# A change to a kernel

A Trainium2 kernel in raw Bass. Each change is traced through the code before it is run; then its result is given, and at the end why.

## The inputs

From the reference program:

~~~python
kernel_name = 'mk_gnn_resnorm_d2_gnn_r8_6a9ec3'
~~~

The reference program's inputs, by name, type and shape:

~~~text
x: float32 [6250, 128]
src: int32 [100000]
dst: int32 [100000]
edge_attr_2: float32 [100000, 2]
edge_attr_8: float32 [100000, 8]
L0_gnn_Wq: float32 [128, 128]
L0_gnn_bq: float32 [128]
L0_gnn_Wk: float32 [128, 128]
L0_gnn_bk: float32 [128]
L0_gnn_Wv: float32 [128, 128]
L0_gnn_bv: float32 [128]
L0_gnn_Wo: float32 [128, 128]
L0_gnn_bo: float32 [128]
L1_gnn_eW1: float32 [258, 128]
L1_gnn_eb1: float32 [128]
L1_gnn_eW2: float32 [128, 128]
L1_gnn_eb2: float32 [128]
L1_gnn_nW1: float32 [256, 128]
L1_gnn_nb1: float32 [128]
L1_gnn_nW2: float32 [128, 128]
L1_gnn_nb2: float32 [128]
~~~

## The kernel

This version passes the check below. Parts that the changes do not touch are left out, as marked.

~~~python
from contextlib import ExitStack
import concourse.bass as bass
from concourse import mybir
ALU = mybir.AluOpType
ACT = mybir.ActivationFunctionType
AX_X = mybir.AxisListType.X
F32 = mybir.dt.float32
BF16 = mybir.dt.bfloat16
I32 = mybir.dt.int32
P = 128
N = 6250
E = 100000
F = 128
H = 8
D = F // H
NW = -(-N // P)
NP = NW * P
LAST = N - (NW - 1) * P
ET = 784
LASTE = E - (P - 1) * ET
G = 4
NT = -(-(E // P + NW) // (2 * G)) * 2 * G
SLOTS = NT * P
PAIRS = NT // (2 * G)
R = 16
C_ATTR, C_DST, C_SL, C_ID = 8, 10, 11, 12
WC = NW + 1
# ... lines 28 to 30 left out
LINE = CT * P
# ... lines 32 to 37 left out
PG = 8
IT = ET // PG
RF = NT // 16
class Ctx:
    pass
def semaphores(nc, stack, names):
    return [stack.enter_context(nc.semaphore(n)) for n in names.split()]
# ... lines 45 to 48 left out
    def enter_context(self, context):
        got = super().enter_context(context)
        self.taken.append(got)
        return got
def wait_count(eng, sem, count):
    if not isinstance(count, int) or count > 0:
        eng.wait_ge(sem, count)
def constants(c):
# ... lines 57 to 62 stand in the diff
    c.ones = sb("ones", [P, P], BF16)
    c.win = {"src": sb("win_src", [1, NT], I32)}
# ... lines 65 to 68 left out
    (s_set, s_lane) = semaphores(nc, c.sems, "const_set lane_number")
    with ExitStack() as t:
        ii = t.enter_context(nc.sbuf_tensor("iota_int", [P, P], I32))
        li = t.enter_context(nc.sbuf_tensor("lane_int", [P, 1], I32))
        lf = t.enter_context(nc.sbuf_tensor("lane_float", [P, 1], F32))
        with nc.Block() as block:
            @block.gpsimd
            def _(pool):
# ... lines 77 to 83 left out
                pool.wait_ge(s_lane, 1)
                pool.tensor_copy(lf[:, :], li[:, :]).then_inc(s_lane, 1)
                pool.wait_ge(s_lane, 2)
# ... lines 87 to 92 stand in the diff
                pool.affine_select(out=c.tri[:, :], in_=c.tri[:, :], compare_op=ALU.is_gt, fill=0.0, base=0,
                                   pattern=[[1, P]], channel_multiplier=-1)
            @block.scalar
            def _(act):
                act.wait_ge(s_lane, 2)
                act.activation(c.mark[:, :], lf[:, :], ACT.Exp, scale=-MARK)
                act.activation(c.unmark[:, :], lf[:, :], ACT.Exp, scale=MARK)
def split_table(c, name):
    nc = c.nc
    s_part, s_rest = semaphores(nc, c.sems, f"{name}_part {name}_rest")
    with nc.Block() as block:
        @block.vector
        def _(dve):
            for j in range(3):
                dve.tensor_copy(c.tab[:, j, :], c.work[:, :]).then_inc(s_part, 1)
                if j < 2:
                    dve.wait_ge(s_part, j + 1)
# ... lines 110 to 115 stand in the diff
    c.s_rfill, c.s_azero = semaphores(nc, c.stack, "records_filled sums_zeroed")
    s_zero, s_rcopy = semaphores(nc, c.sems, "fill_zeroed record_parts")
    e.s_in, e.s_tail = semaphores(nc, c.stack, "edges_in tails_set")
    tail = slice(P - 32, P)
    with nc.Block() as block:
        @block.gpsimd
        def _(pool):
# ... lines 123 to 132 left out
            pool.memset(e.rec[:, :, C_ID + 1:R], 0.0).then_inc(s_rcopy, 1)
        @block.sync
# ... lines 135 to 154 stand in the diff
            dve.tensor_scalar(e.tmpi[:, :], e.ids["src"][:, :], 7, None, ALU.arith_shift_right).then_inc(s_win, 1)
            dve.wait_ge(s_win, 1)
            dve.tensor_copy(e.hi[:, :], e.tmpi[:, :]).then_inc(s_win, 1)
# ... lines 158 to 175 stand in the diff
            step(i, b)
    with eng.Fori(2, IT // 2 - 2) as i:
        for b in range(2):
            step(i, b)
    for i in range(IT // 2 - 2, IT // 2 + lag):
        for b in range(2):
            step(i, b)
def pair_at(i, b, by):
    n = b + by
    at = i + n // 2
# ... lines 186 to 203 stand in the diff
        hist = sb("hist", [P, NW], F32)
        cnti = sb("cnti", [P, NW], I32)
# ... lines 206 to 213 left out
        ps_c = t.enter_context(nc.psum_tensor("ps_count", [P, 512], F32))
        ps_n = t.enter_context(nc.psum_tensor("ps_nodes", [P, 512], F32))
        ps_e = t.enter_context(nc.psum_tensor("ps_ends", [P, 512], F32))
# ... lines 217 to 232 stand in the diff
                pool.tensor_copy(tio[:, :], tii[:, :]).then_inc(s_io, 1)
# ... lines 234 to 263 stand in the diff
                    ins.then_inc(s_step, 1)
                    dve.wait_ge(s_step, steps[0])
                dve.wait_ge(s_mm, IT + 1)
# ... lines 267 to 271 left out
                step(dve.tensor_tensor_scan(ends[:, :], onef[:, 0:NW], til[:, :], 0.0, ALU.mult, ALU.add))
                step(dve.tensor_tensor(til[:, :], ends[:, :], til[:, :], ALU.subtract))
# ... lines 274 to 280 stand in the diff
                for j in range(2):
                    dve.wait_ge(s_row, j + 1)
                    dve.tensor_scalar(c.win["src"][0:1, j * HT:(j + 1) * HT], ps_w[j][0:1, 0:HT], float(NW - 1), None,
# ... lines 284 to 298 stand in the diff
                pe.matmul(ps_c[:, 0:WC], c.ones[:, :], zero[:, 0:WC], start=False, stop=True).then_inc(s_mm, 1)
                pe.wait_ge(s_cnt, 1)
                pe.matmul(ps_n[:, 0:NW], onef[:, :], hist[:, :], start=True, stop=True)
# ... lines 302 to 308 left out
def place_and_project(c, e, a):
# ... lines 310 to 313 left out
     s_line, s_idx, s_rec) = semaphores(nc, c.sems, names)
    s_sent = semaphores(nc, c.stack, "records_sent0 records_sent1")
    (s_turn,) = semaphores(nc, c.sems, "scatter_turn")
    (s_x, s_kout, s_w, s_one, s_mm, s_qv, s_k, s_qp, s_qr, s_ptab, s_first) = semaphores(
# ... lines 318 to 325 stand in the diff
        kept = sb("place_table", [P, 2, PG, WC], F32)
        own = sb("place_masked", [P, PG, WC], F32)
# ... lines 328 to 332 left out
        lane = sb("slot_lane_f", [P, PG], F32)
        line = sb("slot_line_f", [P, PG], F32)
        idx = sb("row_idx", [P, 2, PG], I32)
        out = sb("rec_out", [P, 2, PG, R], F32)
        w = sb("w_qkv", [P, 3 * F], F32)
        bias = sb("b_qkv", [1, 3 * F], F32)
# ... lines 339 to 344 left out
        pst = t.enter_context(nc.psum_tensor("ps_place_t", [P, PG * P], BF16))
        psg = t.enter_context(nc.psum_tensor("ps_gram", [P, PG * P], F32))
        pss = [t.enter_context(nc.psum_tensor(f"ps_slots{b}", [P, 512], F32)) for b in range(2)]
        pstab = t.enter_context(nc.psum_tensor("ps_table", [P, 512], F32))
        psx = t.enter_context(nc.psum_tensor("ps_qkv", [P, 512], F32))
        slots = [pss[b][:, 0:PG * WC].rearrange("p (k w) -> p k w", w=WC) for b in range(2)]
        with nc.Block() as block:
# ... lines 352 to 371 left out
            @block.vector
            def _(dve):
# ... lines 374 to 385 stand in the diff
                    dve.wait_ge(s_gram, g + 1)
                    for n in range(2):
# ... lines 388 to 403 left out
                def tables(win):
                    dve.wait_ge(s_qp, 3 * win + 3)
                    dve.sem_inc(s_ptab, 1)
                    dve.tensor_copy(c.tab[:, :, bass.ds(win * F, F)], qp[:, :, 0:F])
                    dve.tensor_copy(c.vtab[:, :, bass.ds(win * F, F)], qp[:, :, F:2 * F])
                def finish(i, b):
# ... lines 410 to 416 stand in the diff
                    dve.tensor_reduce(slot[:, :], own[:, :, :], AX_X, ALU.add).then_inc(s_red, 1)
                    if win is not None:
# ... lines 419 to 492 left out
            def _(pe):
# ... lines 494 to 496 left out
                def project(win):
# ... lines 498 to 501 left out
                    pe.matmul(psx[:, 0:3 * F], xt[:, :], w[:, :], start=False, stop=True).then_inc(s_mm, 1)
                def turn(i, b):
                    g = 2 * i + b
# ... lines 505 to 511 stand in the diff
                    pe.wait_ge(s_lt, 2 * g + 1)
# ... lines 513 to 516 left out
                def count(i, b, k):
                    g = 2 * i + b
# ... lines 519 to 525 stand in the diff
                    if k == 0:
                        pe.wait_ge(s_gm, g + 1)
# ... lines 528 to 534 stand in the diff
                    here = pair_at(i, b, 0)[2]
# ... lines 536 to 565 left out
NG = NT // G
RING = 4
def each_group(eng, step, lead=0, lag=0, groups=NG, rings=1):
    for g in range(-lead, rings * RING):
        step(g, g % RING)
    with eng.Fori(rings, groups // RING - 1) as i:
        for r in range(RING):
            step(RING * i + r, r)
    for g in range(groups - RING, groups + lag):
        step(g, g % RING)
def group_at(g, r, by, groups=NG):
    there = not isinstance(g, int) or 0 <= g + by < groups
    return g + by, (r + by) % RING, there
def ring_count(g, r, each):
    return (g - r + RING) * (each // RING)
# ... lines 581 to 591 left out
        def _(sp):
            sp.dma_start(c.rec[:, :, :].rearrange("p t r -> p (t r)"), c.rec_dram[:, :]).then_inc(s_r, 16)
            sp.wait_ge(s_r, 16)
# ... lines 595 to 601 left out
    s_turn, s_init = semaphores(nc, c.sems, "sc_gather_turn sc_init")
    GH = G * H
    with ExitStack() as t:
        sb = lambda n, s, d: t.enter_context(nc.sbuf_tensor(n, s, d))
        oh = sb("sc_oh", [P, 2, G, P], BF16)
        oht = sb("sc_oht", [P, 2, G, P], BF16)
        idx = sb("sc_idx", [P, RING, G], I32)
# ... lines 609 to 614 left out
        pst = t.enter_context(nc.psum_tensor("ps_oht", [P, 1024], BF16))
# ... lines 616 to 677 left out
                def one_hots(g, r):
                    act.wait_ge(s_tr, g + 1)
                    wait_count(act, s_q, g - 1)
                    act.activation(oht[:, r % 2].rearrange("p k n -> p (k n)"), pst[:, 0:G * P],
                                   ACT.Copy).then_inc(s_oht, 1)
# ... lines 683 to 732 left out
def softmax(c):
    nc = c.nc
    names = ("sm_step sm_masks sm_cols sm_shifted sm_heads sm_spread sm_less sm_exp sm_sum sm_weight sm_turned sm_kept")
    (s_step, s_mask, s_col, s_shift, s_head, s_spread, s_less, s_exp, s_sum, s_weight, s_tr, s_kept) = semaphores(
        nc, c.sems, names)
# ... lines 738 to 740 left out
    with ExitStack() as t:
        sb = lambda n, s, d: t.enter_context(nc.sbuf_tensor(n, s, d))
# ... lines 743 to 757 left out
        ps_h = t.enter_context(nc.psum_tensor("ps_heads", [P, 512], F32))
        ps_c = t.enter_context(nc.psum_tensor("ps_carry", [P, 512], F32))
        pst = [t.enter_context(nc.psum_tensor(f"ps_weight{b}", [P, 512], F32)) for b in range(2)]
# ... lines 761 to 848 left out
            def _(act):
                for q in range(QUARTERS):
                    qs = slice(q * QL, (q + 1) * QL)
                    act.wait_ge(s_less, q + 1)
                    act.activation(s[:, qs], s[:, qs], ACT.Exp).then_inc(s_exp, 1)
                for n in range(TG):
                    act.wait_ge(s_tr, n + 1)
                    act.activation(s[:, n * 512:(n + 1) * 512], pst[n % 2][:, :], ACT.Copy).then_inc(s_kept, 1)
# ... lines 857 to 882 left out
    (s_oh, s_tr, s_oht, s_v, s_dst, s_away, s_row, s_same, s_con, s_mrg, s_first, s_pick, s_idx, s_out) = semaphores(
        nc, c.sems, names)
    s_sent = semaphores(nc, c.stack, "we_sent0 we_sent1 we_sent2 we_sent3")
    s_turn, s_added, s_pad = semaphores(nc, c.sems, "we_scatter_turn we_sum_free we_padded")
    CP = 256
    with ExitStack() as t:
        sb = lambda n, s, d: t.enter_context(nc.sbuf_tensor(n, s, d))
        oh = sb("we_oh", [P, 2, G, P], BF16)
        oht = sb("we_oht", [P, 2, G, P], BF16)
# ... lines 892 to 896 left out
        idx = sb("we_idx", [P, RING, G], I32)
        con = sb("we_rows", [P, 2, G, F + 1], F32)
        rows = sb("we_merged_rows", [P, RING, G, F + 1], F32)
        pst = t.enter_context(nc.psum_tensor("ps_we_oht", [P, 1024], BF16))
# ... lines 901 to 954 left out
                def index(g, r):
                    b = r % 2
                    dve.wait_ge(s_pick, g + 1)
                    for k in range(G):
                        wait_count(dve, s_sent[k], 16 * (g - RING + 1))
                    dve.tensor_scalar(idx[:, r, :], pick[:, b, :], c.trash[:, 0:1], None, ALU.add).then_inc(s_idx, 1)
# ... lines 961 to 1029 left out
    s_add, s_tr, s_out = semaphores(nc, c.sems, "co_added co_turned co_sums")
    s_in = semaphores(nc, c.sems, "co_in0 co_in1")
    with ExitStack() as t:
        sb = lambda n, s, d: t.enter_context(nc.sbuf_tensor(n, s, d))
# ... lines 1034 to 1039 left out
            def _(sp):
                def load(g, b):
                    wait_count(sp, s_add, 3 * (g - 1))
                    for n in range(ACC):
                        sp.dma_start(cin[:, b, n, 0:batch_size(g), :],
                                     batch_rows(c.acc_dram[n], g)).then_inc(s_in[b], 16)
                each_batch(sp, load)
# ... lines 1047 to 1059 left out
            def _(pe):
                def turn(g, b):
                    pe.wait_ge(s_add, 3 * g + 3)
                    wait_count(pe, s_out, g - 1)
                    for k in range(batch_size(g)):
                        ins = pe.transpose(ps[b][:, k * P:(k + 1) * P], tot[:, b, k * F:(k + 1) * F], c.ident[:, :])
                    ins.then_inc(s_tr, 1)
                each_batch(pe, turn)
            @block.scalar
            def _(act):
                def leave(g, b):
                    m = batch_size(g) * P
                    act.wait_ge(s_tr, g + 1)
                    act.activation(c.vals[:, bass.ds(g * BW * P, m)], ps[b][:, 0:m], ACT.Copy).then_inc(s_out, 1)
                each_batch(act, leave)
# ... lines 1075 to 1077 left out
def each_batch(eng, step, lead=0, lag=0):
# ... lines 1079 to 1091 left out
    for by, work in works:
# ... lines 1093 to 1100 left out
    s_w, s_set, s_turn, s_acc, s_o, s_res = semaphores(nc, c.sems, "ap_in ap_set ap_turn ap_acc ap_o ap_res")
    s_x = semaphores(nc, c.sems, "ap_x_in0 ap_x_in1")
    with ExitStack() as t:
        sb = lambda n, s, d: t.enter_context(nc.sbuf_tensor(n, s, d))
# ... lines 1105 to 1109 left out
        pso = [t.enter_context(nc.psum_tensor(f"ps_o{b}", [P, 512], F32)) for b in range(2)]
        with nc.Block() as block:
            @block.gpsimd
            def _(pool):
                pool.memset(one[:, :], 1.0).then_inc(s_set, 1)
                pool.memset(xr[:, :, :, :], 0.0).then_inc(s_set, 1)
# ... lines 1116 to 1128 left out
            def _(act):
                def sums_in(g, b):
                    n = batch_size(g) * P
                    wait_count(act, s_o, g - 1)
                    act.sem_inc(s_turn, 1)
                    act.activation(accs[:, b, 0:n], c.vals[:, bass.ds(g * BW * P, n)], ACT.Copy).then_inc(s_acc, 1)
                each_batch(act, sums_in)
# ... lines 1136 to 1150 left out
            def _(dve):
                def add(g, b):
                    m = batch_size(g)
                    dve.wait_ge(s_x[b], batch_count(g, b))
                    dve.wait_ge(s_o, g + 1)
                    dve.tensor_tensor(c.work[:, bass.ds(g * BW * F, m * F)], pso[b][:, 0:m * F],
                                      xr[:, b, 0:m, :].rearrange("p w f -> p (w f)"), ALU.add).then_inc(s_res, 1)
                each_batch(dve, add)
# ... lines 1159 to 1163 left out
    (s_eps, s_sum, s_mean, s_cen, s_sq, s_var, s_std, s_rstd, s_norm, s_out) = semaphores(
        nc, c.sems, " ".join(f"{name}_{n}" for n in "eps sum mean centred square var std rstd normed out".split()))
    with ExitStack() as t:
        sb = lambda n, s, d: t.enter_context(nc.sbuf_tensor(name + n, s, d))
# ... lines 1168 to 1177 left out
            def _(pool):
                pool.memset(eps[:, :], EPS).then_inc(s_eps, 1)
# ... lines 1180 to 1236 left out
    s_w, s_set, s_turn, s_dturn, s_xs, s_tr, s_x1t, s_x1tab, s_ab, s_a, s_b = semaphores(
        nc, c.sems, "ei_in ei_set ei_turn ei_dve_turn ei_rows ei_turned ei_x1t ei_x1_table ei_ab ei_a ei_b")
    s_bo = semaphores(nc, c.sems, "ei_b_out0 ei_b_out1")
    with ExitStack() as t:
        sb = lambda n, s, d: t.enter_context(nc.sbuf_tensor(n, s, d))
# ... lines 1242 to 1248 left out
        psa = [t.enter_context(nc.psum_tensor(f"ps_a{b}", [P, 512], F32)) for b in range(2)]
# ... lines 1250 to 1252 left out
            def _(pool):
                pool.memset(one[:, :], 1.0).then_inc(s_set, 1)
# ... lines 1255 to 1315 left out
def attribute_parts(c, a, parts, weights):
    nc = c.nc
    s_w, s_part, s_rest, s_wp, s_sel, s_z = semaphores(nc, c.sems, "ap_w ap_part ap_rest ap_wp ap_sel ap_zeroed")
    K = 9 * 2 * G
    with ExitStack() as t:
        sb = lambda n, s, d: t.enter_context(nc.sbuf_tensor(n, s, d))
# ... lines 1322 to 1326 left out
        with nc.Block() as block:
            @block.gpsimd
            def _(pool):
                pool.memset(wr[:, :], 0.0).then_inc(s_z, 1)
            @block.sync
            def _(sp):
                sp.wait_ge(s_z, 1)
                for n in range(K // 2):
                    sp.dma_start(wr[2 * n:2 * n + 2, :], a["eW1"][2 * F:2 * F + 2, :]).then_inc(s_w, 16)
            @block.vector
            def _(dve):
# ... lines 1338 to 1361 left out
                for k in range(G):
                    dve.tensor_scalar(weights[:, k, :], wp[:, 0, :], sel[:, 0, k:k + 1], None, ALU.mult).then_inc(s_sel, 1)
                    n += 1
                    for i in (1, 2):
                        dve.wait_ge(s_sel, n)
                        dve.scalar_tensor_tensor(out=weights[:, k, :], in0=wp[:, i, :], scalar=sel[:, i, k:k + 1],
                                                 in1=weights[:, k, :], op0=ALU.mult, op1=ALU.add).then_inc(s_sel, 1)
# ... lines 1369 to 1381 stand in the diff
        wc = sb("w_attr", [P, G, F], BF16)
# ... lines 1383 to 1401 stand in the diff
            @block.sync
            def _(sp):
                sp.dma_start(w2[:, :], a["eW2"]).then_inc(s_w, 16)
                sp.dma_start(b2[:, :], row_vector(a["eb2"], F)).then_inc(s_w, 16)
            @block.gpsimd
            def _(pool):
# ... lines 1408 to 1445 stand in the diff
                    for k in range(G):
                        dve.wait_ge(s_add, G * g + k + 1)
# ... lines 1448 to 1516 stand in the diff
                    pe.wait_ge(s_f, g + 1)
                    pe.wait_ge(s_ohf, g + 1)
                    wait_count(pe, s_add, G * (g - 1) + 1)
                    for k in range(G):
                        ins = pe.matmul(pss[b][:, k * P:(k + 1) * P], ef[:, b, k, :], ohf[:, b, k, :],
# ... lines 1522 to 1532 stand in the diff
    s_x = semaphores(nc, c.sems, "nm_x1_in0 nm_x1_in1")
    with ExitStack() as t:
        sb = lambda n, s, d: t.enter_context(nc.sbuf_tensor(n, s, d))
        wx = sb("w_nx", [P, F], F32)
        wa = sb("w_na", [P, F], F32)
        w2 = sb("w_n2", [P, F], F32)
        b1 = sb("b_n1", [P, 1], F32)
        b2 = sb("b_n2", [1, F], F32)
# ... lines 1541 to 1543 left out
        psh = [t.enter_context(nc.psum_tensor(f"ps_h{b}", [P, 512], F32)) for b in range(2)]
        pso = [t.enter_context(nc.psum_tensor(f"ps_nm_o{b}", [P, 512], F32)) for b in range(2)]
        with nc.Block() as block:
            @block.gpsimd
            def _(pool):
                pool.memset(one[:, :], 1.0).then_inc(s_set, 1)
# ... lines 1550 to 1579 left out
            def _(act):
                act.wait_ge(s_w, 80)
                def hidden(g, b):
                    n = batch_size(g) * P
                    act.wait_ge(s_pre, g + 1)
                    wait_count(act, s_o, g - 1)
                    act.activation(hid[:, b, 0:n], psh[b][:, 0:n], ACT.Silu, bias=b1[:, 0:1]).then_inc(s_hid, 1)
                each_batch(act, hidden)
            @block.vector
            def _(dve):
                def add(g, b):
                    m = batch_size(g)
                    dve.wait_ge(s_x[b], batch_count(g, b))
                    dve.wait_ge(s_o, g + 1)
                    dve.tensor_tensor(c.work[:, bass.ds(g * BW * F, m * F)], pso[b][:, 0:m * F],
                                      xr[:, b, 0:m, :].rearrange("p w f -> p (w f)"), ALU.add).then_inc(s_res, 1)
                each_batch(dve, add)
# ... lines 1597 to 1600 left out
        def _(pool):
            for s in sems:
                pool.sem_clear(s)
def program(nc, a, out):
    with ExitStack() as stack:
# ... lines 1606 to 1609 left out
        c.b_dram = dram("b_rows_dram", [NP, F])
        c.x1_dram = dram("x1_rows_dram", [NP, F])
        c.rec_dram = dram("records_dram", [P, NT * R])
# ... lines 1613 to 1616 left out
        sb = lambda st, n, s, d: st.enter_context(nc.sbuf_tensor(n, s, d))
        with Epoch() as c.sems:
            constants(c)
            c.tab = sb(stack, "tab", [P, 3, NP], BF16)
            c.rec = sb(stack, "records", [P, NT, R], F32)
            with ExitStack() as values:
                c.vtab = sb(values, "value_tab", [P, 3, NP], BF16)
# ... lines 1624 to 1630 stand in the diff
                    c.fill = sb(st, "zero_rows", [P, ZC * F], F32)
                    with ExitStack() as st2:
                        e.tmpi = sb(st2, "tmp_int", [P, ET], I32)
# ... lines 1634 to 1649 left out
        c.work = sb(stack, "work", [P, NP], F32)
        c.vals = sb(stack, "vals", [P, NP], F32)
# ... lines 1652 to 1661 left out
def kernel(**inputs):
# ... lines 1663 to 1665 left out
    given = {k.split("gnn_")[-1]: np.asarray(v) for k, v in inputs.items()}
# ... lines 1667 to 1679 left out
~~~

## The check

Each version is built for the chip and then run in the instruction-level simulator with its race detector on. The run must end, and the outputs must be finite and agree with the reference within bounds. A version can fail by a data race, a semaphore race, a deadlock, NaN or inf, wrong values, a read of memory that it has not written, or a refusal by the build. The simulator fills memory that was never written with NaN and refuses most reads of bytes that still belong to an earlier tile. The race detector takes semaphore waits and drains, with what follows from them, as order. Queue order serves between TensorE's matmuls and transposes, except in the row-tile case below; on another engine it does not order a compute instruction's write after an earlier compute instruction's read, whatever the distance. It also counts as data races, when nothing orders them, two engines on one PSUM bank and 32-partition quadrant, reads included; two matmuls from different row tiles of one tiling mode into one bank and quadrant; and two Pool instructions in which different Q7 cores both read or both write the same 16 partitions, the cores being counted from each operand's start partition. A wait on an engine's compute instruction covers its earlier compute instructions. Most reads of SBUF or PSUM bytes last written under another tensor's name are refused, padding included.

## Change 1, to the kernel above

~~~diff
--- before.py
+++ after.py
@@ -57,6 +57,7 @@
     nc, k = c.nc, c.stack
     sb = lambda n, s, d: k.enter_context(nc.sbuf_tensor(n, s, d))
     c.iota = sb("iota", [P, P], F32)
+    c.iotab = sb("iota_by_tile", [P, P, PG], BF16)
     c.ident = sb("ident", [P, P], F32)
     c.identb = sb("identb", [P, P], BF16)
     c.tri = sb("tri", [P, P], BF16)
@@ -87,6 +88,7 @@
                 pool.tensor_scalar(c.trash[:, :], lf[:, :], float(NP + P // 2), None, ALU.add)
                 pool.wait_ge(s_set, 5)
                 pool.tensor_copy(c.iota[:, :], ii[:, :])
+                pool.tensor_copy(c.iotab[:, :, :], ii[:, :].unsqueeze(2).to_broadcast([P, P, PG]))
                 for m, v in ((c.ident, 1.0), (c.identb, 1.0)):
                     pool.affine_select(out=m[:, :], in_=m[:, :], compare_op=ALU.not_equal, fill=v, base=0,
                                        pattern=[[-1, P]], channel_multiplier=1)
@@ -110,6 +112,10 @@
                     dve.tensor_tensor(c.work[:, :], c.work[:, :], c.tab[:, j, :], ALU.subtract).then_inc(s_rest, 1)
                     dve.wait_ge(s_rest, j + 1)
 SIDES = ("src", "dst")
+def edge_parts(buf, given, n):
+    rows = lambda p0, p1, t0, t1: bass.AP(given.tensor, p0 * ET * n + t0 * n, [[ET * n, p1 - p0], [1, (t1 - t0) * n]])
+    return ((buf[:, 0:LASTE * n], rows(0, P, 0, LASTE)),
+            (buf[0:P - 1, LASTE * n:ET * n], rows(0, P - 1, LASTE, ET)))
 def load_edges(c, a, e):
     nc = c.nc
     s_def, s_ids, s_win, s_lane = semaphores(nc, c.sems, "defaults_set ids_in window_of lane_of")
@@ -135,20 +141,13 @@
         def _(sp):
             sp.wait_ge(s_def, 2)
             for s in SIDES:
-                sp.dma_start(e.ids[s][0:P - 1, :], a[s][0:(P - 1) * ET].rearrange("(p t) -> p t", p=P - 1)
-                             ).then_inc(s_ids, 16)
-                sp.dma_start(e.ids[s][P - 1:P, 0:LASTE], a[s][(P - 1) * ET:E].rearrange("(o t) -> o t", o=1)
-                             ).then_inc(s_ids, 16)
+                for to, given in edge_parts(e.ids[s], a[s], 1):
+                    sp.dma_start(to, given).then_inc(s_ids, 16)
             sp.wait_ge(e.s_tail, 2)
             for buf, name, n in ((e.attr, "edge_attr_2", 2), (e.mask, "edge_attr_8", H)):
-                sp.dma_start(buf[0:P - 1, :], a[name][0:(P - 1) * ET, :].rearrange("(p t) c -> p (t c)", p=P - 1)
-                             ).then_inc(e.s_in, 16)
-                sp.dma_start(buf[P - 1:P, 0:LASTE * n], a[name][(P - 1) * ET:E, :].rearrange("(o t) c -> o (t c)", o=1)
-                             ).then_inc(e.s_in, 16)
+                for to, given in edge_parts(buf, a[name].rearrange("e c -> (e c)"), n):
+                    sp.dma_start(to, given).then_inc(e.s_in, 16)
             sp.wait_ge(s_zero, 2)
-            for j in range(NT // RF):
-                sp.dma_start(c.rec_dram[:, j * RF * R:(j + 1) * RF * R],
-                             c.rfill[:, :, :].rearrange("p t r -> p (t r)")).then_inc(c.s_rfill, 16)
         @block.vector
         def _(dve):
             dve.wait_ge(s_ids, 64)
@@ -158,18 +157,19 @@
             dve.wait_ge(s_win, 2)
             dve.tensor_scalar(e.tmpi[:, :], e.ids["src"][:, :], P - 1, None, ALU.bitwise_and).then_inc(s_lane, 1)
             dve.wait_ge(s_lane, 1)
+            dve.tensor_copy(e.lane[:, :], e.tmpi[:, :]).then_inc(s_lane, 1)
             dve.tensor_copy(e.rec[:, :, C_SL], e.tmpi[:, :]).then_inc(s_lane, 1)
         @block.scalar
         def _(act):
             act.wait_ge(s_ids, 64)
             act.activation(e.rec[:, :, C_ID], e.ids["src"][:, :], ACT.Copy).then_inc(s_rcopy, 1)
             act.activation(e.rec[:, :, C_DST], e.ids["dst"][:, :], ACT.Copy).then_inc(s_rcopy, 1)
-def windows_onehot(dve, c, e, t0, n, out):
-    return dve.tensor_tensor(out, e.hi[:, bass.ds(t0, n)].unsqueeze(2).to_broadcast([P, n, WC]),
-                             c.iota[:, 0:WC].unsqueeze(1).to_broadcast([P, n, WC]), ALU.is_equal)
-def nodes_onehot(dve, c, e, t0, n, out):
-    return dve.tensor_tensor(out, c.iota[:, :].unsqueeze(1).to_broadcast([P, n, P]),
-                             e.rec[:, bass.ds(t0, n), C_SL].unsqueeze(2).to_broadcast([P, n, P]), ALU.is_equal)
+def windows_onehot(dve, c, e, t0, out):
+    return dve.tensor_tensor(out, c.iotab[:, 0:WC, :], e.hi[:, bass.ds(t0, PG)].unsqueeze(1).to_broadcast([P, WC, PG]),
+                             ALU.is_equal)
+def nodes_onehot(dve, c, e, t0, out):
+    return dve.tensor_tensor(out, c.iotab[:, :, :], e.lane[:, bass.ds(t0, PG)].unsqueeze(1).to_broadcast([P, P, PG]),
+                             ALU.is_equal)
 def each_pair(eng, step, lead=0, lag=0):
     for i in range(-lead, 2):
         for b in range(2):
@@ -186,18 +186,14 @@
     return at, n % 2, not isinstance(at, int) or 0 <= at < IT // 2
 def count_nodes(c, e):
     nc = c.nc
-    s_win, s_near, s_far, s_mm, s_step, s_turn, s_past, s_row, s_cnt, s_pre = semaphores(
-        nc, c.sems, "count_windows count_near count_far counted base_step ends_turned tile_past tile_windows "
+    s_win, s_lane, s_mm, s_step, s_turn, s_past, s_row, s_cnt, s_pre = semaphores(
+        nc, c.sems, "count_windows count_lanes counted base_step ends_turned tile_past tile_windows "
         "node_counts nodes_before")
-    s_z, s_io, s_rec, s_dist, s_square = semaphores(nc, c.sems,
-                                                    "zero_set tile_iota record_attrs count_distance count_square")
-    HG = PG // 2
+    s_z, s_f, s_io, s_rec = semaphores(nc, c.sems, "zero_set float_masks tile_iota record_attrs")
     with ExitStack() as t:
         sb = lambda n, s, d: t.enter_context(nc.sbuf_tensor(n, s, d))
-        ohl = sb("count_oh", [P, 2, PG, P], BF16)
-        ohw = sb("count_ohw", [P, 2, PG, WC], BF16)
-        dist = sb("count_dist", [P, 2, HG, P], F32)
-        square = sb("count_square", [P, 2, HG, P], F32)
+        ohl = sb("count_oh", [P, 2, P, PG], BF16)
+        ohw = sb("count_ohw", [P, 2, WC, PG], BF16)
         zero = sb("count_zero", [P, P], BF16)
         onef = sb("ones_f", [P, P], F32)
         trif = sb("tri_f", [P, P], F32)
@@ -217,16 +213,14 @@
         ps_w = [t.enter_context(nc.psum_tensor(f"ps_win{n}", [P, 512], F32)) for n in range(2)]
         HT = NT // 2
         with nc.Block() as block:
+            @block.sync
+            def _(sp):
+                for j in range(NT // RF):
+                    sp.dma_start(c.rec_dram[:, j * RF * R:(j + 1) * RF * R],
+                                 c.rfill[:, :, :].rearrange("p t r -> p (t r)")).then_inc(c.s_rfill, 16)
             @block.gpsimd
             def _(pool):
                 pool.memset(zero[:, :], 0.0).then_inc(s_z, 1)
-                def far(i, b):
-                    g = 2 * i + b
-                    wait_count(pool, s_square, g - 1)
-                    pool.tensor_tensor(dist[:, b], c.iota[:, :].unsqueeze(1).to_broadcast([P, HG, P]),
-                                       e.rec[:, bass.ds(g * PG + HG, HG), C_SL].unsqueeze(2).to_broadcast([P, HG, P]),
-                                       ALU.subtract).then_inc(s_dist, 1)
-                each_pair(pool, far)
                 pool.memset(endc[:, :], 1e9).then_inc(s_z, 1)
                 pool.iota(tii[:, :], pattern=[[1, CT], [CT, CHUNKS]], base=0, channel_multiplier=0).then_inc(s_io, 1)
                 pool.wait_ge(s_io, 1)
@@ -234,30 +228,20 @@
                 pool.memset(e.start[:, NW:WC], NOSLOT).then_inc(s_z, 1)
             @block.scalar
             def _(act):
-                act.activation(onef[:, :], c.ones[:, :], ACT.Copy).then_inc(s_z, 1)
-                act.activation(trif[:, :], c.tri[:, :], ACT.Copy).then_inc(s_z, 1)
-                def far(i, b):
-                    g = 2 * i + b
-                    act.wait_ge(s_dist, g + 1)
-                    act.activation(square[:, b], dist[:, b], ACT.Square).then_inc(s_square, 1)
-                    act.wait_ge(s_square, g + 1)
-                    wait_count(act, s_mm, g - 1)
-                    act.activation(ohl[:, b, HG:PG, :], square[:, b], ACT.Relu, bias=onef[:, 0:1], scale=-1.0
-                                   ).then_inc(s_far, 1)
-                act.wait_ge(s_z, 3)
-                each_pair(act, far)
+                act.activation(onef[:, :], c.ones[:, :], ACT.Copy).then_inc(s_f, 1)
+                act.activation(trif[:, :], c.tri[:, :], ACT.Copy).then_inc(s_f, 1)
                 act.wait_ge(e.s_in, 64)
                 act.activation(e.rec[:, :, 0:H], e.mask[:, :].rearrange("p (t h) -> p t h", h=H), ACT.Copy).then_inc(s_rec, 1)
                 act.activation(e.rec[:, :, C_ATTR:C_ATTR + 2], e.attr[:, :].rearrange("p (t h) -> p t h", h=2),
                                ACT.Copy).then_inc(s_rec, 1)
             @block.vector
             def _(dve):
-                def near(i, b):
+                def one_hots(i, b):
                     g = 2 * i + b
                     wait_count(dve, s_mm, g - 1)
-                    windows_onehot(dve, c, e, g * PG, PG, ohw[:, b]).then_inc(s_win, 1)
-                    nodes_onehot(dve, c, e, g * PG, HG, ohl[:, b, 0:HG, :]).then_inc(s_near, 1)
-                each_pair(dve, near)
+                    windows_onehot(dve, c, e, g * PG, ohw[:, b]).then_inc(s_win, 1)
+                    nodes_onehot(dve, c, e, g * PG, ohl[:, b]).then_inc(s_lane, 1)
+                each_pair(dve, one_hots)
                 steps = [0]
                 def step(ins):
                     steps[0] += 1
@@ -274,7 +258,7 @@
                 step(dve.tensor_scalar(base[:, :], til[:, :], float(P), None, ALU.mult))
                 dve.tensor_tensor(e.start[:, 0:NW], ps_n[:, 256:256 + NW], base[:, :], ALU.add)
                 dve.wait_ge(s_turn, 1)
-                dve.wait_ge(s_z, 5)
+                dve.wait_ge(s_z, 3)
                 step(dve.tensor_copy(endc[0:NW, :], ps_e[0:NW, 0:1]))
                 dve.wait_ge(s_io, 2)
                 dve.tensor_scalar(past[:, :], tio[:, :], endc[:, 0:1], None, ALU.is_ge).then_inc(s_past, 1)
@@ -284,15 +268,15 @@
                                       ALU.min)
             @block.tensor
             def _(pe):
-                pe.wait_ge(s_z, 3)
+                pe.wait_ge(s_z, 1)
+                pe.wait_ge(s_f, 2)
                 pe.matmul(ps_c[:, 0:WC], c.ones[:, :], zero[:, 0:WC], start=True, stop=False)
                 def count(i, b):
                     g = 2 * i + b
                     pe.wait_ge(s_win, g + 1)
-                    pe.wait_ge(s_near, g + 1)
-                    pe.wait_ge(s_far, g + 1)
+                    pe.wait_ge(s_lane, g + 1)
                     for k in range(PG):
-                        ins = pe.matmul(ps_c[:, 0:WC], ohl[:, b, k, :], ohw[:, b, k, :],
+                        ins = pe.matmul(ps_c[:, 0:WC], ohl[:, b, :, k], ohw[:, b, :, k],
                                         start=False, stop=False, skip_group_check=True)
                     ins.then_inc(s_mm, 1)
                 each_pair(pe, count)
@@ -318,8 +302,8 @@
         nc, c.sems, "x_in k_out w_in one_set qkv_ready qv_read k_read qv_part qv_rest qv_table table_set")
     with ExitStack() as t:
         sb = lambda n, s, d: t.enter_context(nc.sbuf_tensor(n, s, d))
-        ohl = sb("place_oh", [P, 2, PG, P], BF16)
-        ohw = sb("place_ohw", [P, 2, PG, WC], BF16)
+        ohl = sb("place_oh", [P, 2, P, PG], BF16)
+        ohw = sb("place_ohw", [P, 2, WC, PG], BF16)
         lt = sb("place_oh_t", [P, PG, P], BF16)
         ltf = sb("place_oh_tf", [P, 2, PG, P], F32)
         gm = sb("place_earlier", [P, 2, PG, P], BF16)
@@ -374,12 +358,12 @@
                 def nodes(i, b):
                     g = 2 * i + b
                     wait_count(dve, s_hist, PG * (g - 1))
-                    nodes_onehot(dve, c, e, g * PG, PG, ohl[:, b]).then_inc(s_ohl, 1)
+                    nodes_onehot(dve, c, e, g * PG, ohl[:, b]).then_inc(s_ohl, 1)
                 def windows(i, b):
                     g = 2 * i + b
                     wait_count(dve, s_slots, g - 1)
                     wait_count(dve, s_msk, g - 1)
-                    windows_onehot(dve, c, e, g * PG, PG, ohw[:, b]).then_inc(s_ohw, 1)
+                    windows_onehot(dve, c, e, g * PG, ohw[:, b]).then_inc(s_ohw, 1)
                 def earlier(i, b):
                     g = 2 * i + b
                     wait_count(dve, s_slots, g - 1)
@@ -410,7 +394,7 @@
                     g = 2 * i + b
                     win = i if b == 1 else None
                     dve.wait_ge(s_slots, g + 1)
-                    dve.tensor_tensor(own[:, :, :], slots[b], ohw[:, b], ALU.mult).then_inc(s_msk, 1)
+                    dve.tensor_tensor(own[:, :, :], slots[b], ohw[:, b].rearrange("p w k -> p k w"), ALU.mult).then_inc(s_msk, 1)
                     if win is not None:
                         part(win, 0)
                     dve.wait_ge(s_msk, g + 1)
@@ -505,7 +489,7 @@
                     pe.wait_ge(s_ohl, g + 1)
                     wait_count(pe, s_lt, 2 * g)
                     for k in range(PG):
-                        ins = pe.transpose(pst[:, k * P:(k + 1) * P], ohl[:, b, k, :], c.identb[:, :])
+                        ins = pe.transpose(pst[:, k * P:(k + 1) * P], ohl[:, b, :, k], c.identb[:, :])
                     ins.then_inc(s_tr, 1)
                 def gram(i, b):
                     g = 2 * i + b
@@ -519,7 +503,7 @@
                     if k == 0:
                         pe.wait_ge(s_ohw, g + 1)
                     pe.wait_ge(s_tab, PG * g + k + 1)
-                    pe.matmul(pstab[:, 0:WC], ohl[:, b, k, :], ohw[:, b, k, :], start=False, stop=True,
+                    pe.matmul(pstab[:, 0:WC], ohl[:, b, :, k], ohw[:, b, :, k], start=False, stop=True,
                               skip_group_check=True).then_inc(s_hist, 1)
                 def slots_of(i, b, k):
                     g = 2 * i + b
@@ -528,7 +512,7 @@
                         pe.wait_ge(s_lt, 2 * g + 2)
                         wait_count(pe, s_msk, g - 1)
                     pe.matmul(slots[b][:, k, :], ltf[:, b, k, :], kept[:, b, k, :], start=True, stop=False)
-                    ins = pe.matmul(slots[b][:, k, :], gm[:, b, k, :], ohw[:, b, k, :], start=False, stop=True)
+                    ins = pe.matmul(slots[b][:, k, :], gm[:, b, k, :], ohw[:, b, :, k], start=False, stop=True)
                     if k == PG - 1:
                         ins.then_inc(s_slots, 1)
                 def step(i, b):
@@ -1369,13 +1353,14 @@
                         n += 1
 def edges(c, a):
     nc = c.nc
-    names = ("ed_weights ed_padded ed_onehot ed_onehot_f ed_turned ed_onehot_t ed_index ed_attr ed_attr_turned "
-             "ed_attr_t ed_z ed_h ed_o ed_ob ed_f ed_sums ed_added")
-    (s_w, s_pad, s_oh, s_ohf, s_tr, s_oht, s_idx, s_at, s_atr, s_att, s_z, s_h, s_o, s_ob, s_f, s_sum,
-     s_add) = semaphores(nc, c.sems, names)
+    names = ("ed_weights ed_padded ed_onehot ed_onehot_f ed_turned ed_onehot_t ed_index ed_attr ed_z ed_sum_z ed_h "
+             "ed_h_turned ed_h_t ed_o ed_f ed_sums ed_added ed_bias")
+    (s_w, s_pad, s_oh, s_ohf, s_tr, s_oht, s_idx, s_at, s_z, s_zs, s_h, s_htr, s_ht, s_o, s_f, s_sum,
+     s_add, s_bias) = semaphores(nc, c.sems, names)
     s_b = semaphores(nc, c.stack, "ed_b_in0 ed_b_in1 ed_b_in2 ed_b_in3")
     (s_turn,) = semaphores(nc, c.sems, "ed_gather_turn")
     K = 9 * 2 * G
+    GP = G * P
     with ExitStack() as t:
         sb = lambda n, s, d: t.enter_context(nc.sbuf_tensor(n, s, d))
         parts = c.work[:, 0:NT * 3].bitcast(BF16)
@@ -1383,19 +1368,20 @@
         attribute_parts(c, a, parts, wc)
         w2 = sb("w_2", [P, F], F32)
         b2 = sb("b_2", [P, F], F32)
+        b2p = sb("b_2_parts", [P, 3, F], BF16)
+        b2k = sb("b_2_rows", [P, F], BF16)
         oh = sb("ed_oh", [P, RING, G, P], BF16)
         ohf = sb("ed_ohf", [P, 2, G, P], F32)
-        oht = sb("ed_oht", [P, 2, G, P], BF16)
+        oht = sb("ed_oht", [P, 2, G + 1, P], BF16)
         idx = sb("ed_idx", [P, RING, G], I32)
-        bg = sb("ed_bg", [P, RING, G, F], F32)
+        bg = sb("ed_bg", [P, RING, G * F], F32)
         attr = sb("ed_attrs", [P, RING, P], BF16)
-        att = sb("ed_atts", [P, 2, P], BF16)
-        h = sb("ed_hs", [P, 2, G * P], F32)
-        ob = sb("ed_obs", [P, 2, G * F], F32)
+        h = sb("ed_hs", [P, 2, G * F], F32)
+        ht = sb("ed_hts", [P, 2, GP], F32)
         ef = sb("ed_efs", [P, 2, G, F], F32)
         pst = t.enter_context(nc.psum_tensor("ps_ed_oht", [P, 1024], BF16))
-        psa = t.enter_context(nc.psum_tensor("ps_ed_att", [P, 1024], BF16))
         psz = [t.enter_context(nc.psum_tensor(f"ps_z{b}", [P, 512], F32)) for b in range(2)]
+        psh = t.enter_context(nc.psum_tensor("ps_ed_ht", [P, 512], F32))
         pso = [t.enter_context(nc.psum_tensor(f"ps_ed_o{b}", [P, 512], F32)) for b in range(2)]
         pss = [t.enter_context(nc.psum_tensor(f"ps_ed_s{b}", [P, 512], F32)) for b in range(2)]
         with nc.Block() as block:
@@ -1408,38 +1394,36 @@
                 pool.memset(attr[:, :, :], 0.0).then_inc(s_pad, 1)
                 def gather(g, r):
                     pool.wait_ge(s_idx, g + 1)
-                    wait_count(pool, s_z, g - RING + 1)
+                    wait_count(pool, s_zs, g - RING + 1)
                     pool.sem_inc(s_turn, 1)
                     for k in range(G):
-                        pool.indirect_dma_start(bg[:, r, k, :], None, c.b_dram[:, :],
+                        pool.indirect_dma_start(bg[:, r, k * F:(k + 1) * F], None, c.b_dram[:, :],
                                                 bass.IndirectOffsetOnAxis(ap=idx[:, r, k:k + 1], axis=0)
                                                 ).then_inc(s_b[r], 16)
                 each_group(pool, gather)
             @block.vector
             def _(dve):
-                dve.wait_ge(s_pad, 1)
-                dve.wait_ge(s_w, 32)
-                dve.memset(c.vals[:, :], 0.0).then_inc(s_add, 1)
+                def index(g, r):
+                    dve.tensor_copy(idx[:, r, :], c.rec[:, bass.ds(g * G, G), C_DST]).then_inc(s_idx, 1)
                 def front(g, r):
-                    wait_count(dve, s_z, g - RING + 1)
+                    wait_count(dve, s_tr, g - RING + 1)
                     wait_count(dve, s_ohf, g - RING + 1)
                     rec = c.rec[:, bass.ds(g * G, G), :]
-                    dve.tensor_copy(idx[:, r, :], rec[:, :, C_DST]).then_inc(s_idx, 1)
                     lane_onehot(dve, c, rec[:, :, C_SL], oh[:, r]).then_inc(s_oh, 1)
                     dve.tensor_copy(attr[:, r, 0:K].rearrange("p (j x) -> p j x", j=3),
                                     parts[:, bass.ds(g * 6 * G, 6 * G)].unsqueeze(1).to_broadcast([P, 3, 6 * G])
                                     ).then_inc(s_at, 1)
-                def middle(g, r):
+                def summed(g, r):
                     b = r % 2
+                    dve.wait_ge(s_z, g + 1)
+                    dve.wait_ge(s_b[r], ring_count(g, r, 16 * G))
+                    wait_count(dve, s_htr, g - 1)
+                    dve.tensor_tensor(h[:, b, :], psz[b][:, :], bg[:, r, :], ALU.add).then_inc(s_zs, 1)
+                def widen(g, r):
                     dve.wait_ge(s_oh, g + 1)
                     wait_count(dve, s_sum, g - 1)
-                    dve.tensor_copy(ohf[:, b].rearrange("p k n -> p (k n)"),
+                    dve.tensor_copy(ohf[:, r % 2].rearrange("p k n -> p (k n)"),
                                     oh[:, r].rearrange("p k n -> p (k n)")).then_inc(s_ohf, 1)
-                    dve.wait_ge(s_o, g + 1)
-                    wait_count(dve, s_f, g - 1)
-                    dve.tensor_tensor(ob[:, b, :].rearrange("p (k f) -> p k f", k=G),
-                                      pso[b][:, :].rearrange("p (k f) -> p k f", k=G),
-                                      b2[:, :].unsqueeze(1).to_broadcast([P, G, F]), ALU.add).then_inc(s_ob, 1)
                 def back(g, r):
                     win = load_windows(dve, c, c.dve_regs, "src", g)
                     dve.wait_ge(s_sum, g + 1)
@@ -1448,69 +1432,92 @@
                         acc = c.vals[:, bass.ds(win[k] * P, P)]
                         dve.tensor_tensor(acc, acc, pss[r % 2][:, k * P:(k + 1) * P], ALU.add).then_inc(s_add, 1)
                 def step(g, r):
-                    for by, work in ((2, front), (-1, middle), (-3, back)):
+                    for by, work in ((-1, summed), (3, index), (-2, widen), (2, front), (-4, back)):
                         at, slot, there = group_at(g, r, by)
                         if there:
                             work(at, slot)
-                each_group(dve, step, lead=2, lag=3)
+                dve.memset(c.vals[:, :], 0.0).then_inc(s_add, 1)
+                dve.wait_ge(s_pad, 1)
+                dve.wait_ge(s_w, 32)
+                n = 0
+                for j in range(3):
+                    dve.tensor_copy(b2p[:, j, :], b2[:, :]).then_inc(s_bias, 1)
+                    n += 1
+                    dve.wait_ge(s_bias, n)
+                    if j < 2:
+                        dve.tensor_tensor(b2[:, :], b2[:, :], b2p[:, j, :], ALU.subtract).then_inc(s_bias, 1)
+                        n += 1
+                        dve.wait_ge(s_bias, n)
+                dve.tensor_scalar(b2k[:, :], b2p[:, 0, :], c.ident[:, 0:1], None, ALU.mult).then_inc(s_bias, 1)
+                for j in (1, 2):
+                    n += 1
+                    dve.wait_ge(s_bias, n)
+                    dve.scalar_tensor_tensor(out=b2k[:, :], in0=b2p[:, j, :], scalar=c.ident[:, j:j + 1],
+                                             in1=b2k[:, :], op0=ALU.mult, op1=ALU.add).then_inc(s_bias, 1)
+                each_group(dve, step, lead=3, lag=4, rings=2)
             @block.scalar
             def _(act):
                 def turned(g, r):
                     act.wait_ge(s_tr, g + 1)
                     wait_count(act, s_z, g - 1)
-                    act.activation(oht[:, r % 2].rearrange("p k n -> p (k n)"), pst[:, 0:G * P],
+                    act.activation(oht[:, r % 2].rearrange("p k n -> p (k n)"), pst[:, 0:GP + P],
                                    ACT.Copy).then_inc(s_oht, 1)
-                    act.wait_ge(s_atr, g + 1)
-                    act.activation(att[:, r % 2, :], psa[:, 0:P], ACT.Copy).then_inc(s_att, 1)
                 def hidden(g, r):
-                    act.wait_ge(s_z, g + 1)
+                    act.wait_ge(s_zs, g + 1)
+                    act.activation(h[:, r % 2, :], h[:, r % 2, :], ACT.Silu).then_inc(s_h, 1)
+                def columns(g, r):
+                    act.wait_ge(s_htr, g + 1)
                     wait_count(act, s_o, g - 1)
-                    act.activation(h[:, r % 2, :], psz[r % 2][:, :], ACT.Silu).then_inc(s_h, 1)
+                    act.activation(ht[:, r % 2, :], psh[:, :], ACT.Copy).then_inc(s_ht, 1)
                 def feature(g, r):
-                    act.wait_ge(s_ob, g + 1)
+                    act.wait_ge(s_o, g + 1)
                     wait_count(act, s_sum, g - 1)
-                    act.activation(ef[:, r % 2].rearrange("p k f -> p (k f)"), ob[:, r % 2, :],
+                    act.activation(ef[:, r % 2].rearrange("p k f -> p (k f)"), pso[r % 2][:, :],
                                    ACT.Silu).then_inc(s_f, 1)
                 def step(g, r):
-                    for by, work in ((1, turned), (0, hidden), (-1, feature)):
+                    for by, work in ((-1, hidden), (1, turned), (-1, columns), (-2, feature)):
                         at, slot, there = group_at(g, r, by)
                         if there:
                             work(at, slot)
-                each_group(act, step, lead=1, lag=1)
+                each_group(act, step, lead=1, lag=2, rings=2)
             @block.tensor
             def _(pe):
                 pe.wait_ge(s_w, 32)
+                pe.wait_ge(s_bias, 8)
                 def turn(g, r):
                     pe.wait_ge(s_oh, g + 1)
+                    pe.wait_ge(s_at, g + 1)
                     wait_count(pe, s_oht, g)
                     for k in range(G):
-                        ins = pe.transpose(pst[:, k * P:(k + 1) * P], oh[:, r, k, :], c.identb[:, :])
-                    ins.then_inc(s_tr, 1)
-                    pe.wait_ge(s_at, g + 1)
-                    wait_count(pe, s_att, g)
-                    pe.transpose(psa[:, 0:P], attr[:, r, :], c.identb[:, :]).then_inc(s_atr, 1)
+                        pe.transpose(pst[:, k * P:(k + 1) * P], oh[:, r, k, :], c.identb[:, :])
+                    pe.transpose(pst[:, GP:GP + P], attr[:, r, :], c.identb[:, :]).then_inc(s_tr, 1)
                 def inputs(g, r):
                     b = r % 2
                     win = load_windows(pe, c, c.pe_regs, "src", g)
                     pe.wait_ge(s_oht, g + 1)
-                    pe.wait_ge(s_att, g + 1)
-                    wait_count(pe, s_h, g - 1)
-                    pe.wait_ge(s_b[r], ring_count(g, r, 16 * G))
+                    wait_count(pe, s_zs, g - 1)
                     for k in range(G):
-                        z = psz[b][:, k * P:(k + 1) * P]
-                        pe.matmul(z, wc[:, k, :], att[:, b, :], start=True, stop=False)
+                        z = psz[b][:, k * F:(k + 1) * F]
+                        pe.matmul(z, oht[:, b, G, :], wc[:, k, :], start=True, stop=False)
                         for j in range(3):
-                            pe.matmul(z, c.tab[:, j, bass.ds(win[k] * F, F)], oht[:, b, k, :],
-                                      start=False, stop=False)
-                        ins = pe.matmul(z, bg[:, r, k, :], c.ident[:, :], start=False, stop=True)
+                            ins = pe.matmul(z, oht[:, b, k, :], c.tab[:, j, bass.ds(win[k] * F, F)],
+                                            start=False, stop=(j == 2))
                     ins.then_inc(s_z, 1)
+                def turn_hidden(g, r):
+                    pe.wait_ge(s_h, g + 1)
+                    wait_count(pe, s_ht, g)
+                    for k in range(G):
+                        ins = pe.transpose(psh[:, k * P:(k + 1) * P], h[:, r % 2, k * F:(k + 1) * F], c.ident[:, :])
+                    ins.then_inc(s_htr, 1)
                 def second(g, r):
                     b = r % 2
-                    pe.wait_ge(s_h, g + 1)
-                    wait_count(pe, s_ob, g - 1)
+                    pe.wait_ge(s_ht, g + 1)
+                    wait_count(pe, s_f, g - 1)
+                    pe.matmul(pso[b][:, :].rearrange("p (k f) -> p k f", k=G), c.ones[:, :],
+                              b2k[:, :].unsqueeze(1).to_broadcast([P, G, F]), start=True, stop=False)
                     for k in range(G):
-                        ins = pe.matmul(pso[b][:, k * F:(k + 1) * F], h[:, b, k * P:(k + 1) * P], w2[:, :],
-                                        start=True, stop=True)
+                        ins = pe.matmul(pso[b][:, k * F:(k + 1) * F], ht[:, b, k * P:(k + 1) * P], w2[:, :],
+                                        start=False, stop=(k == G - 1))
                     ins.then_inc(s_o, 1)
                 def sums(g, r):
                     b = r % 2
@@ -1522,11 +1529,11 @@
                                         start=True, stop=True)
                     ins.then_inc(s_sum, 1)
                 def step(g, r):
-                    for by, work in ((1, turn), (0, inputs), (-1, second), (-2, sums)):
+                    for by, work in ((1, turn), (0, inputs), (-3, sums), (-1, turn_hidden), (-2, second)):
                         at, slot, there = group_at(g, r, by)
                         if there:
                             work(at, slot)
-                each_group(pe, step, lead=1, lag=2)
+                each_group(pe, step, lead=1, lag=3, rings=2)
 def node_mlp(c, a):
     nc = c.nc
     s_w, s_set, s_pre, s_hid, s_o, s_res = semaphores(nc, c.sems, "nm_in nm_set nm_pre nm_hid nm_o nm_res")
@@ -1624,7 +1631,8 @@
                 with ExitStack() as st:
                     e = Ctx()
                     e.ids = {s: sb(st, "ids_" + s, [P, ET], I32) for s in SIDES}
-                    e.hi = sb(st, "win_of", [P, ET], F32)
+                    e.hi = sb(st, "win_of", [P, ET], BF16)
+                    e.lane = sb(st, "lane_of", [P, ET], BF16)
                     e.start = sb(st, "starts", [P, WC], F32)
                     e.rec = c.rec[:, 0:ET, :]
                     c.rfill = sb(st, "rfill", [P, RF, R], F32)
~~~

### Trace

1. Hunks in order.
 - constants: new `c.iotab` [P,P,PG] BF16, written by Pool from `ii`.
 - load_edges: `edge_parts` replaces four DMA forms; the `c.s_rfill` DMAs leave; `e.lane` BF16 is written.
 - one-hot helpers: out layout becomes [P, w, PG].
 - count_nodes: `far` on Pool and ACT, `dist`, `square` go; `s_f` and `s_lane` come; rfill DMAs arrive on sync.
 - place: `ohl`, `ohw` in the new layout, PE operands strided.
 - edges: z is now edge-major; `psa`, `att`, `ob` go; `psh`, `ht`, `b2p`, `b2k`, `s_zs`, `s_htr`, `s_ht`, `s_bias` come; `oht` has G+1 blocks; rings=2.
 - program: `e.hi` BF16, `e.lane` BF16.

2. `c.iotab`: the copy follows `pool.wait_ge(s_set, 5)`, the wait that already guards the read of `ii` for `c.iota`. It covers all 128x8 elements; values 0 to 127 are exact in BF16. The readers stand in later blocks, as do those of `c.iota`.

3. `edge_parts`: LASTE = 100000 - 127*784 = 432. First piece: partitions 0..127, elements p*784..+431; the last is 99999, inside E. Second: partitions 0..126, 432..783; the last is 126*784+783 = 99567. Partition 127 beyond 432 keeps its default. Do the pieces overlap? Columns 0:432 and 432:784 are disjoint. Two sides times two pieces times 16 = 64 = `wait_ge(s_ids, 64)`; `e.s_in` likewise reaches 64. The base offset is taken as 0; that is right for whole input tensors, and `a["src"]` and `a[name]` are separate named inputs. Whether any is a view lies in left-out lines.

4. `e.lane` is copied from `tmpi` after `wait_ge(s_lane, 1)`; only DVE increments `s_lane`. Full width, tail included. `e.hi` in BF16 holds window numbers far below 256, exact. The helpers read `ds(g*PG, PG)`: g = 97 gives 776..783, in range.

5. rfill DMAs: `sp.wait_ge(s_zero, 2)` remains in load_edges, so the fill is complete before that block ends and count_nodes reads it. `c.rfill` is in `st`, not `st2`. NT = 832, RF = 52, 16 DMAs, so `c.s_rfill` still totals 256. The consumer wait is in left-out lines; its count does not change.

6. count_nodes semaphores. `s_z` now has three Pool increments: zero, endc, start. PE waits 1 for `zero` and DVE waits 3; ACT no longer adds, so 5 becomes 3 correctly. `s_f` reaches 2 from ACT; PE waits 2. Does DVE read `onef` in the scan without a wait? It waits `s_mm >= IT + 1`, reached only after PE passed `s_f`, so the order follows. Nine names meet nine targets, four meet four.
 One-hots: g=0,1 do not wait; g=2 waits `s_mm` 1, PE's count(0) on slot 0; g=97 waits 96. PE waits `s_win` and `s_lane` g+1. Operands `ohl[:, b, :, k]` have partition dim 0 and element step 8, which the operand rule in the Trainium skill's SBUF page permits. ACT's writes to `e.rec` no longer meet a DVE reader, since the helpers read `e.lane`.

7. place: transpose, histogram and `gm` products use `[:, b, :, k]`; the multiply uses `ohw[:, b].rearrange("p w k -> p k w")`, shape [P,8,50] matching `slots[b]`. Waits `s_hist`, `s_slots`, `s_msk` are untouched. The same layout is used by every printed reader.

8. edges, banks: pst, psz x2, psh, pso x2, pss x2 = 8. `pst[:, 0:GP + P]` is 640 of 1024 BF16 columns; `oht` has 5*128 = 640. The attribute transpose carries `s_tr`, last in PE order, so `s_tr` covers all five.

9. Bias preparation. Does `s_bias` reach 8? Copies and subtractions give 1..5, the tensor_scalar 6, the two fused steps 7 and 8; each reader waits n first. `b2k` has part j on row j and zeros elsewhere; ones.T @ b2k restores b2 on every partition. `s_w` 32 covers both loads.

10. edges, algebra: lhsT `oht[:, b, k, :]` is [node, edge], rhs the table [node, F], so z is [edge, F]; `bg` rows are [edge, F] too. lhsT `oht[:, b, G, :]` is [attribute, edge] with `wc[:, k, :]`. Silu, transpose to [F, edge], then `w2` gives [edge, F], the layout `feature` already needs.

11. Accumulation flags. In psz each k opens with start=True, clearing bits of the whole bank; finished columns keep their data, and k closes before k+1 opens. In pso one start=True matmul writes all 512 columns and sets their bits; four matmuls with start=False add to disjoint quarters. By the Trainium skill's PSUM page this sums correctly. The last alone carries stop; the page says stop has no effect on the chip. How a group check regards a group closed by a quarter is not printed, so it remains a small risk.

12. Buffer reuse in edges.
 - `idx[r]` is rewritten by `index(g)` with no wait of its own. Could gather(g-4) still read it? In DVE step s, `summed(s-1)` comes first and waits all 64 increments on `s_b` for group s-1; then `index(s+3)` writes the same slot. s=1: gather 0 landed, then index 4. Closed by `(-1, summed), (3, index)`.
 - `bg[r]`: gather(4) waits `s_zs` 1, summed(0).
 - `h[b]`: summed(g) waits `s_htr` g-1, turn_hidden(g-2); the in-place Silu precedes that transpose through `s_h`.
 - psz[b]: inputs(g) waits `s_zs` g-1. psh: turn_hidden(g) waits `s_ht` g. ht: columns(g) waits `s_o` g-1. pso: second(g) waits `s_f` g-1.
 - oht: turned(g) waits `s_z` g-1. ef and ohf wait `s_sum` g-1. pss waits `s_add` 4(g-1)+1, which back(g-2) completes.
 - oh and attr: front(g) waits `s_tr` and `s_ohf` g-3.
 `ring_count` with r=0 in a trip: summed has at = 4i-1, slot 3, wait 16*4i = 64i, the total of ring i-1.

13. Deadlock. DVE step s: summed(s-1) needs inputs(s-1), PE step s-1; widen and back need sums(s-4), PE step s-1; front(s+2) needs `s_ohf` from widen(s-2), earlier in the same step. ACT step s: hidden needs summed of DVE step s; turned needs turn of PE step s; columns needs turn_hidden, feature needs second(s-2), both PE step s. PE step s: turn_hidden(s-1) needs hidden, first in ACT step s; second(s-2) needs columns of ACT step s-1; sums(s-3) needs feature(s-3), ACT step s-1. PE's turn precedes turn_hidden, so ACT's order hidden, turned, columns, feature closes no cycle.

14. Ends: index(0) at s=-3 matches lead 3. With 208 groups, Fori(2, 51) covers 8..203; index reaches 206 there and 207 at s=204. feature(207) at 209, sums(207) at 210, back(207) at 211 match lags 2, 3, 4.

15. Space in edges: `iotab` 2048, b2p 768, b2k 256, ht 4096, oht 512 against att 512 and ob 4096 removed: +3072 bytes. The printed tensors sum to roughly 184 KB of about 208 KiB. count_nodes loses 8192 and gains 2048. place grows by 2048 only; its total cannot be formed.

16. No fault was found. The riskiest new access is the unguarded `idx` rewrite, closed by `dve.wait_ge(s_b[r], ring_count(g, r, 16 * G))` in the preceding `summed`. Remaining doubt lies with the partial-stop group in pso and unseen allocation. The forecast is a pass.

Verdict before the run: it passes the check (chance of passing: 83 in 100).

### Result

The version passed the check.

## Why change 1 passed

A near version failed with a semaphore race:

~~~text
SemaphoreRace: PE (I-271) waits for semaphore $121 zero_set >= 3, which can be met by Pool (I-170) (incremented it to 1), Activation (I-178) (incremented it to 2), Pool (I-171) (incremented it to 3) and also by Pool (I-170) (incremented it to 1), Activation (I-178) (incremented it to 2), Activation (I-179) (incremented it to 4): on hardware the wait may pass after either.
~~~

From that version to this one:

~~~diff
--- before.py
+++ after.py
@@ -190,5 +190,5 @@
         nc, c.sems, "count_windows count_lanes counted base_step ends_turned tile_past tile_windows "
         "node_counts nodes_before")
-    s_z, s_io, s_rec = semaphores(nc, c.sems, "zero_set tile_iota record_attrs")
+    s_z, s_f, s_io, s_rec = semaphores(nc, c.sems, "zero_set float_masks tile_iota record_attrs")
     with ExitStack() as t:
         sb = lambda n, s, d: t.enter_context(nc.sbuf_tensor(n, s, d))
@@ -229,6 +229,6 @@
             @block.scalar
             def _(act):
-                act.activation(onef[:, :], c.ones[:, :], ACT.Copy).then_inc(s_z, 1)
-                act.activation(trif[:, :], c.tri[:, :], ACT.Copy).then_inc(s_z, 1)
+                act.activation(onef[:, :], c.ones[:, :], ACT.Copy).then_inc(s_f, 1)
+                act.activation(trif[:, :], c.tri[:, :], ACT.Copy).then_inc(s_f, 1)
                 act.wait_ge(e.s_in, 64)
                 act.activation(e.rec[:, :, 0:H], e.mask[:, :].rearrange("p (t h) -> p t h", h=H), ACT.Copy).then_inc(s_rec, 1)
@@ -259,5 +259,5 @@
                 dve.tensor_tensor(e.start[:, 0:NW], ps_n[:, 256:256 + NW], base[:, :], ALU.add)
                 dve.wait_ge(s_turn, 1)
-                dve.wait_ge(s_z, 5)
+                dve.wait_ge(s_z, 3)
                 step(dve.tensor_copy(endc[0:NW, :], ps_e[0:NW, 0:1]))
                 dve.wait_ge(s_io, 2)
@@ -269,5 +269,6 @@
             @block.tensor
             def _(pe):
-                pe.wait_ge(s_z, 3)
+                pe.wait_ge(s_z, 1)
+                pe.wait_ge(s_f, 2)
                 pe.matmul(ps_c[:, 0:WC], c.ones[:, :], zero[:, 0:WC], start=True, stop=False)
                 def count(i, b):
~~~

The easiest place to break was the start of `count_nodes`. Deleting `each_pair(pool, far)` puts Pool's memset of `endc` right after its memset of `zero`. In the near version ACT's two casts also incremented `s_z`. `pe.wait_ge(s_z, 3)` could then be met by Pool (I-170), Activation (I-178) and Pool (I-171), with Activation (I-179) still missing. By code order I-171 is likely the `endc` memset and I-179 the `trif` cast. The message states the deciding rule: different sets of increments can meet one wait.

The earlier kernel also shared `s_z` and waited for 3. There, Pool's third `far` waited for `s_square` 1, and ACT produced that only after `act.wait_ge(s_z, 3)`. So the first three increments had to be `zero`, `onef` and `trif`.

The passing version gives ACT's casts their own `s_f`. `pe.wait_ge(s_f, 2)` needs both casts. All three `s_z` increments now come from Pool, in queue order: 1 means `zero`, and DVE's wait for 3 covers `endc`.

On a chip. No chip run of this version is shown, and a pass in the simulator leaves that open.

The trace in hindsight. The forecast was right. Step 6 decided it: three Pool increments on `s_z`, two ACT increments on `s_f`, and matching waits. Step 6 recounts the split correctly, but does not say that the removed `far` loop had been what ordered the shared count. Step 16 names the `idx` rewrite as the riskiest access; that is soundly closed by `summed`, but the near run points to `s_z`. The pass settles, for the check, the open doubts of step 11 on the group check's view of the partly stopped `pso` group, of step 15 on unseen allocation, and of step 3 on the base offset. Steps 3, 5 and 15 lean in part on left-out lines, and say so.

To carry over. When a change deletes a loop that stood between two increments of a semaphore fed by two engines, recheck whether a partial-count wait can now be met by a later increment of one engine in place of the other's; a separate semaphore per engine closes it.
